# A change to a kernel

A Trainium2 kernel in raw Bass. Each change is traced through the code before it is run; then its result is given, and at the end why.

## The inputs

The reference program's inputs, by name, type and shape:

~~~text
L0_attn_a_x: float32 [2, 2048, 512]
L0_attn_a_W_rvk: float32 [1536, 512]
L0_attn_a_W_out: float32 [512, 512]
L0_attn_a_time_decay: float32 [512]
L0_attn_a_time_first: float32 [512]
L0_attn_b_in_proj_w: float32 [2048, 512]
L0_attn_b_conv_w: float32 [1024, 1, 4]
L0_attn_b_conv_b: float32 [1024]
L0_attn_b_x_proj_w: float32 [160, 1024]
L0_attn_b_dt_proj_w: float32 [1024, 128]
L0_attn_b_dt_proj_b: float32 [1024]
L0_attn_b_A_log: float32 [1024, 16]
L0_attn_b_D_param: float32 [1024]
L0_attn_b_out_proj_w: float32 [512, 1024]
L0_ffn_lut: float32 [16]
L0_ffn_gate_idx: int32 [1376, 512]
L0_ffn_up_idx: int32 [1376, 512]
L0_ffn_down_idx: int32 [512, 1376]
~~~

## The kernel

This version passes the check below. Parts that the changes do not touch are left out, as marked.

~~~python
from contextlib import ExitStack
import concourse.bass as bass
from concourse import mybir
ALU = mybir.AluOpType
ACT = mybir.ActivationFunctionType
F32 = mybir.dt.float32
I32 = mybir.dt.int32
P = 128
# ... lines 9 to 14 stand in the diff
TURN_AT = 6
G_SILU = (2, 5)
F1_EVAC = 8
F1_SILU = (13, 16, 19, 22, 25, 27)
F2_STAT = 2
F2_NORM = 27
F1_RES = 35
# ... lines 22 to 27 stand in the diff
def hybrid_block_kernel(
    nc, x, w_rvk, w_out, decay, first, idx, lut, w_in, conv_w, conv_b, w_x, w_dt, b_dt, a_log, d_skip, w_o, inner, out
):
    N, H = x.shape
    KH = H // P
    NC = N // CH
    SEQ = NC // 2
    E = w_in.shape[1] // 2
    ME = E // P
    S = a_log.shape[2]
    R = w_dt.shape[0]
    KC = conv_w.shape[2]
    IN = inner
    MI = -(-IN // P)
# ... lines 42 to 45 left out
    NP = (MI + 1) // 2
    NE = S * ME // 2
# ... lines 48 to 55 left out
    with ExitStack() as ctx:
        sem = lambda name: ctx.enter_context(nc.semaphore(name))
        def buf(stack, name, shape, dt=F32):
            return stack.enter_context(nc.sbuf_tensor(name, [P] + shape, dt))
        wffn = buf(ctx, "wffn", [WF])
        wg = wffn[:, 0:GU].rearrange("p (k n) -> p k n", k=KH)
        wu = wffn[:, GU:2 * GU].rearrange("p (k n) -> p k n", k=KH)
        wd = wffn[:, 2 * GU:WF].rearrange("p (k n) -> p k n", k=MI)
        ident = buf(ctx, "ident", [P])
        keep = buf(ctx, "keep", [NC + 1])
        floor = buf(ctx, "floor", [NC + 1])
        mhalf = buf(ctx, "mhalf", [TT])
        bnst = buf(ctx, "bnst", [TT, 6])
        mv = buf(ctx, "mv", [TT, 2])
# ... lines 70 to 75 stand in the diff
        par_loaded = sem("par_loaded")
        x_loaded = [sem(f"x_loaded{s}") for s in range(2)]
        xr_loaded = sem("xr_loaded")
        x1_stored = sem("x1_stored")
        idx_loaded = [sem(f"idx_loaded{h}") for h in range(2)]
        dec_ready = sem("dec_ready")
        dec_step = sem("dec_step")
        dec_stored = [sem(f"dec_stored{h}") for h in range(2)]
        a_stat, a_var, a_veps, a_rstd, a_xn = sem("a_stat"), sem("a_var"), sem("a_veps"), sem("a_rstd"), sem("a_xn")
        a_tr, a_xnT, a_rvk, a_evac = sem("a_tr"), sem("a_xnT"), sem("a_rvk"), sem("a_evac")
        a_carry, a_o, a_do, a_ko, a_eo, a_ek = sem("a_carry"), sem("a_o"), sem("a_do"), sem("a_ko"), sem("a_eo"), sem("a_ek")
        a_q, a_ln, a_lse, a_kl = sem("a_q"), sem("a_ln"), sem("a_lse"), sem("a_kl")
        a_new, a_beta, a_old, a_nv, a_s = sem("a_new"), sem("a_beta"), sem("a_old"), sem("a_nv"), sem("a_s")
        a_mix, a_y, a_out, a_resid = sem("a_mix"), sem("a_y"), sem("a_out"), sem("a_resid")
        with ExitStack() as pa:
# ... lines 91 to 132 left out
            def _(sp):
# ... lines 134 to 142 left out
                def store_piece(q, h, more):
# ... lines 144 to 146 left out
                    sp.dma_start(wffn[:, bass.ds(q * DEC, w)], nA[h][:, 0:w].bitcast(F32)).then_inc(dec_stored[h], 16)
                    if more:
                        sp.dma_start(ix[h][:], idx[:, bass.ds((q + 2) * DEC, DEC)]).then_inc(idx_loaded[h], 16)
                def step(c, s, more_x, more_d, more_idx, back):
# ... lines 151 to 154 left out
                    if back:
# ... lines 156 to 161 left out
                    if back:
# ... lines 163 to 187 left out
            def _(pool):
# ... lines 189 to 194 left out
                def root(g):
                    pool.wait_ge(a_veps, g + 1)
                    nc.gpsimd.tensor_tensor(rstd[:], veps[:], mhalf[:], ALU.pow).then_inc(a_rstd, 1)
                def outputs(c, s):
                    pool.wait_ge(a_s, KH * (c + 1))
                    nc.gpsimd.tensor_tensor(MX[:], vv[s][:], sX[:, :, 0:CH], ALU.subtract).then_inc(a_mix, 1)
                    pool.wait_ge(a_mix, 3 * c + 1)
                    nc.gpsimd.tensor_tensor(MX[:], MX[:], BT[:], ALU.mult).then_inc(a_mix, 1)
                    pool.wait_ge(a_mix, 3 * c + 2)
                    nc.gpsimd.tensor_tensor(MX[:], MX[:], sX[:, :, 0:CH], ALU.add).then_inc(a_mix, 1)
                    pool.wait_ge(a_mix, 3 * c + 3)
                    pool.wait_ge(a_out, c)
                    nc.gpsimd.tensor_tensor(yT[:], MX[:], sg[s][:], ALU.mult).then_inc(a_y, 1)
                def step(c, s, front, back):
                    if not back:
                        root(0)
                        root(1)
                    if back:
                        pool.wait_ge(a_o, KH * (c + 1))
                        nc.gpsimd.tensor_tensor(EO[:], oX[:, :, 0:CH], oX[:, :, 1:CH + 1], ALU.subtract).then_inc(a_do, 1)
# ... lines 215 to 221 left out
                        nc.gpsimd.tensor_tensor(NV[:], EK[:], vv[s][:], ALU.mult).then_inc(a_nv, 1)
                        nc.gpsimd.tensor_scalar(EO[:], EK[:], -1.0, 1.0, ALU.mult, ALU.add).then_inc(a_old, 1)
# ... lines 224 to 226 left out
            def _(act):
                N_ = nc.scalar
                act.wait_ge(par_loaded, 80)
                N_.activation(ndec[:], dec[:], ACT.Exp).then_inc(setup_step, 1)
                def step(c, s, front, back):
                    f, sf = c + 1, 1 - s
                    if not back:
                        act.wait_ge(a_tr, 1)
                        N_.activation(xnT[:], trP[:], ACT.Copy).then_inc(a_xnT, 1)
                    if back:
                        N_.preload_act_table_set("natural_log_exp_and_others")
                        act.wait_ge(a_do, c + 1)
                        act.wait_ge(setup_step, 3)
                        for m in range(KH):
                            N_.activation(EO[:, m, :], EO[:, m, :], ACT.Exp, bias=dec[:, m:m + 1]).then_inc(a_eo, 1)
                        act.wait_ge(a_ko, c + 1)
                        N_.activation(EK[:], EK[:], ACT.Exp).then_inc(a_ek, 1)
                    if front:
                        act.wait_ge(a_kl, least(f - 1))
                        for h in range(2):
                            act.wait_ge(a_rvk, 6 * f + h + 1)
                            N_.activation(kk[sf][:, 2 * h:2 * h + 2, :], rvkP[h][:], ACT.Copy).then_inc(a_evac, 1)
                    if back:
                        act.wait_ge(a_q, KH * (c + 1))
                        N_.activation(EK[:], qX[:, :, 1:CH + 1], ACT.Ln).then_inc(a_ln, 1)
                        act.wait_ge(a_kl, c + 1)
                        act.wait_ge(a_mix, least(3 * c - 1))
                        for m in range(KH):
                            N_.activation(BT[:, m, :], EO[:, m, :], ACT.Sigmoid, bias=fst[:, m:m + 1]).then_inc(a_beta, 1)
                        for m in range(KH):
                            N_.activation(EK[:, m, :], EO[:, m, :], ACT.Sigmoid, bias=ndec[:, m:m + 1]).then_inc(a_new, 1)
                    if front:
                        act.wait_ge(a_y, least(f - 1))
                        for h in range(2):
                            act.wait_ge(a_rvk, 6 * f + 3 + h)
                            N_.activation(sg[sf][:, 2 * h:2 * h + 2, :], rvkP[(2 + h) % 3][:], ACT.Sigmoid).then_inc(a_evac, 1)
                        act.wait_ge(a_mix, least(3 * f - 5))
                        for h in range(2):
                            act.wait_ge(a_rvk, 6 * f + 5 + h)
                            N_.activation(vv[sf][:, 2 * h:2 * h + 2, :], rvkP[1 + h][:], ACT.Copy).then_inc(a_evac, 1)
                        if not (isinstance(c, int) and c == NC - 2):
                            act.wait_ge(a_tr, f + 2)
                            N_.activation(xnT[:], trP[:], ACT.Copy).then_inc(a_xnT, 1)
                steps_a(step, act)
            @block.tensor
            def _(pe):
# ... lines 273 to 289 left out
                def step(c, s, front, back):
                    f = c + 1
                    if not back:
                        turn(0)
                    if front:
                        pe.wait_ge(a_xnT, f + 1)
                        for u, (part, h) in enumerate(((2, 0), (2, 1), (0, 0), (0, 1), (1, 0), (1, 1))):
                            if u == 4 and back and not (isinstance(c, int) and c == 0):
# ... lines 298 to 311 left out
            def _(dve):
                V = nc.vector
                V.memset(keep[:], 1.0)
# ... lines 315 to 319 left out
                V.memset(keep[:, 0:NC:SEQ], 0.0)
                V.memset(floor[:, 0:NC:SEQ], FLOOR)
                V.tensor_scalar(dec[:], ndec[:], -1.0, None, ALU.mult).then_inc(setup_step, 1)
# ... lines 323 to 360 left out
                def resid(c):
                    dve.wait_ge(a_out, c + 1)
                    dve.wait_ge(xr_loaded, 16 * (c + 1))
                    V.tensor_tensor(XR[:].rearrange("p t d -> p (t d)"), trP[:].rearrange("p a n -> p (a n)"),
                                    XR[:].rearrange("p t d -> p (t d)"), ALU.add).then_inc(a_resid, 1)
                def stats(g, s):
# ... lines 367 to 371 left out
                    for t in range(TT):
                        V.bn_aggr(mv[:, t, :], bnst[:, t, :]).then_inc(a_var, 1)
                    dve.wait_ge(a_var, TT * (g + 1))
                    V.tensor_scalar(veps[:], mv[:, :, 1], EPS, None, ALU.add).then_inc(a_veps, 1)
                def norm(g, s):
                    dve.wait_ge(a_rstd, g + 1)
                    dve.wait_ge(a_tr, g)
                    for t in range(TT):
                        V.tensor_scalar(xn[:, t, :], X[s][:, t, :], mv[:, t, 0:1], rstd[:, t:t + 1],
                                        ALU.subtract, ALU.mult).then_inc(a_xn, 1)
                def step(c, s, front, back):
                    if not back:
                        stats(0, 0)
                        norm(0, 0)
                        stats(1, 1)
                        decode(0, 0, 0)
                        norm(1, 1)
                        decode(1, 1, 0)
                        decode(2, 0, 1)
                    if back:
                        k_, l_ = keep[:, bass.ds(c, 1)], floor[:, bass.ds(c, 1)]
                        dve.wait_ge(a_do, c)
                        dve.wait_ge(a_kl, c)
                        V.tensor_scalar(oX[:, :, 0:1], oX[:, :, CH:CH + 1], k_, l_, ALU.mult, ALU.add).then_inc(a_carry, 1)
                        V.tensor_scalar(lX[:, :, 0:1], lX[:, :, CH:CH + 1], k_, l_, ALU.mult, ALU.add).then_inc(a_carry, 1)
                        dve.wait_ge(a_ln, c)
                        V.tensor_scalar(qX[:, :, 0:1], qX[:, :, CH:CH + 1], k_, None, ALU.mult).then_inc(a_carry, 1)
                        dve.wait_ge(a_evac, 6 * c + 2)
                        dve.wait_ge(a_carry, 4 * c + 3)
                        for m in range(KH):
                            V.tensor_tensor_scan(oX[:, m, 1:CH + 1], dec[:, m:m + 1].to_broadcast([P, CH]), kk[s][:, m, :],
                                                 oX[:, m, 0:1], ALU.add, ALU.max).then_inc(a_o, 1)
                        dve.wait_ge(a_o, KH * (c + 1))
                        V.tensor_tensor(EK[:], kk[s][:], oX[:, :, 1:CH + 1], ALU.subtract).then_inc(a_ko, 1)
# ... lines 406 to 409 left out
                        for m in range(KH):
                            V.tensor_tensor_scan(qX[:, m, 1:CH + 1], EO[:, m, :], EK[:, m, :], qX[:, m, 0:1], ALU.mult, ALU.add).then_inc(a_q, 1)
                        more = front and not (isinstance(c, int) and c == NC - 2)
                        if more:
                            stats(c + 2, s)
                        dve.wait_ge(a_ln, c + 1)
                        V.tensor_tensor(lX[:, :, 1:CH + 1], EK[:], oX[:, :, 1:CH + 1], ALU.add).then_inc(a_lse, 1)
                        dve.wait_ge(a_lse, c + 1)
                        V.tensor_tensor(EO[:], kk[s][:], lX[:, :, 0:CH], ALU.subtract).then_inc(a_kl, 1)
# ... lines 419 to 422 left out
                        if more:
                            norm(c + 2, s)
                        dve.wait_ge(a_mix, 3 * c)
                        V.tensor_scalar(sX[:, :, 0:1], sX[:, :, CH:CH + 1], k_, None, ALU.mult).then_inc(a_carry, 1)
                        dve.wait_ge(a_old, c + 1)
                        dve.wait_ge(a_nv, c + 1)
                        dve.wait_ge(a_carry, 4 * (c + 1))
                        for m in range(KH):
                            V.tensor_tensor_scan(sX[:, m, 1:CH + 1], EO[:, m, :], NV[:, m, :], sX[:, m, 0:1], ALU.mult, ALU.add).then_inc(a_s, 1)
                steps_a(step, dve)
                resid(NC - 1)
        win = buf(ctx, "win", [KH, 2 * E])
        wx = buf(ctx, "wx", [ME, R + 2 * S])
        wdt = buf(ctx, "wdt", [E])
        wo = buf(ctx, "wo", [ME, H])
# ... lines 438 to 443 stand in the diff
        X3 = buf(ctx, "X3", [TT, H])
        nrm = buf(ctx, "nrm", [TT, H])
        nT = buf(ctx, "nT", [KH, CH])
        hT = buf(ctx, "hT", [MI, CH])
        U = buf(ctx, "U", [ME, CH])
        delta = buf(ctx, "delta", [ME, CH])
        yacc = buf(ctx, "yacc", [ME, CH])
        sgm = buf(ctx, "sgm", [ME, CH])
        bcS = buf(ctx, "bcS", [CH])
        dtl = buf(ctx, "dtl", [CH])
        xext = [buf(ctx, f"xext{s}", [2, CH + KC - 1]) for s in range(2)]
        cc = buf(ctx, "cc", [ME, KC - 1])
        hc = buf(ctx, "hc", [S, ME])
        BC = [buf(ctx, f"BC{s}", [2, CH]) for s in range(3)]
        dBu = [buf(ctx, f"dBu{s}", [2, CH]) for s in range(4)]
        prod = [buf(ctx, f"prod{s}", [2, CH]) for s in range(2)]
        W = [ctx.enter_context(nc.psum_tensor(f"W{s}", [P, 4, CH], F32)) for s in range(2)]
        D = ctx.enter_context(nc.psum_tensor("D", [P, ME, CH], F32))
        wts_loaded, small_loaded = sem("wts_loaded"), sem("small_loaded")
        b_setup = sem("b_setup")
# ... lines 464 to 477 stand in the diff
            return ("F1", 1) if isinstance(i, int) and i == 0 else ("F1", i + 2)
        def late(i):
            return ("F1", 2) if isinstance(i, int) and i == 0 else ("F2", i - 1)
        norms, ffns, loads = [("F1", 0), ("M", 0)], [("F1", 0)], [("x1", 0)]
        for i in range(NC):
            norms += [early(i)] * (i + 2 < NC) + [late(i)] + [("M", i + 1)] * (i + 1 < NC)
            ffns += [early(i)] * (i + 2 < NC) + [late(i)]
            loads += [("x1", i + 2)] * (i + 2 < NC) + [("x2", i + 1)] * (0 < i < NC - 1)
        norms, ffns = norms + [("F2", NC - 1)], ffns + [("F2", NC - 1)]
        def number(order, kind, chunk):
            if isinstance(chunk, int):
                return order.index((kind, chunk))
            lo = {"F1": 3, "F2": 0, "M": 2, "x1": 3, "x2": 2}[kind]
            at = [order.index((kind, n)) for n in range(lo, lo + NC - 3)]
            step = at[1] - at[0]
            assert at == list(range(at[0], at[-1] + 1, step))
            return chunk * step + (at[0] - lo * step)
        norm_no = lambda kind, chunk: number(norms, kind, chunk)
        ffn_no = lambda kind, chunk: number(ffns, kind, chunk)
# ... lines 497 to 503 left out
        def places(f1):
            if f1:
                return dict(norm=F2_NORM, evac=F2_EVAC, silu=F2_SILU, res=F2_RES, m_stat=M_STAT, m_norm=M_NORM, m_evac=NE)
            return dict(norm=F2_STAT + 1, evac=F1_EVAC + 2, silu=[e + 3 for e in F1_SILU], res=F1_RES + 3,
                        m_stat=F1_RES - 6, m_norm=F1_RES - 4, m_evac=F1_RES + 7)
        SIDE_0, SIDE_EARLY, SIDE_LAST = 1, 0, 0
        def side_late(f1):
            return 1 - SIDE_EARLY if f1 else SIDE_EARLY
        def pool_pairs(f1):
            return 3 if f1 else 2
        def steps_less(i):
            return max(i - (NC - 2), 0) if isinstance(i, int) else 0
        def pool_sums(i):
            return S * (3 * i - steps_less(i))
        def dve_sums(i):
            return S * (i + steps_less(i))
        def rows(p):
            return [(m, LAST if m == MI - 1 else P) for m in (2 * p, 2 * p + 1) if m < MI]
        with nc.Block() as block:
            @block.sync
            def _(sp):
                sp.dma_start(XM[:], x1_d[0]).then_inc(xm_loaded, 16)
                for t, d in ((A, a_log), (cw, conv_w), (cb, conv_b), (bdt, b_dt), (dsk, d_skip)):
                    sp.dma_start(t[:], d).then_inc(small_loaded, 16)
                sp.dma_start(X3[:], x1_d[1]).then_inc(x3_loaded, 16)
# ... lines 529 to 532 left out
                def keep_x2(i, rows_):
                    sp.wait_ge(f_res, ffn_no("F1", i) + 1)
                    sp.wait_ge(small_loaded, 80)
                    sp.dma_start(x2_d[i], rows_[:]).then_inc(x2_stored, 16)
                def load_x2(i, stored):
                    sp.wait_ge(x2_stored, 16 * stored)
                    sp.wait_ge(small_loaded, 80)
                    sp.dma_start(XM[:], x2_d[i]).then_inc(xm_loaded, 16)
                def step(i, back, f1, more):
                    if f1:
                        sp.wait_ge(n_done, TT * (norm_no("M", i) + 1))
                        sp.wait_ge(small_loaded, 80)
                        sp.dma_start(XM[:], x1_d[i + 2]).then_inc(xm_loaded, 16)
                    elif more:
                        sp.wait_ge(n_done, TT * (norm_no("M", i) + 1))
                        load_x2(i + 1, NC)
                    sp.wait_ge(m_bcS, i + 1)
                    sp.wait_ge(small_loaded, 80)
                    sp.dma_start(bc_d[i].rearrange("a n t -> (a n) t"), bcS[0:2 * S, :]).then_inc(bc_stored, 16)
                    sp.wait_ge(bc_stored, 16 * (i + 1))
                    sp.wait_ge(small_loaded, 80)
                    for n in range(S):
                        if n >= 3:
                            sp.wait_ge(s_prod, NE * i + 4 * (n - 2))
                            sp.wait_ge(small_loaded, 80)
                        sp.dma_start(BC[n % 3][:], bc_d[i][:, n, :].partition_broadcast(P)).then_inc(bc_loaded[n % 3], 16)
                        if n == 10 and f1:
                            if back:
                                keep_x2(i + 2, XM)
                            else:
                                keep_x2(1, X3)
                        if n == 12 and f1 and back:
                            load_x2(i + 1, i + 3)
                    if not back:
                        keep_x2(2, XM)
                        sp.wait_ge(n_done, TT * (norm_no("M", 1) + 1))
                        sp.wait_ge(x2_stored, 16 * 3)
                    if back:
                        sp.wait_ge(f_res, ffn_no("F2", i - 1) + 1)
                        sp.wait_ge(small_loaded, 80)
                        sp.dma_start(out_t[i - 1], X3[:]).then_inc(out_stored, 16)
                        sp.wait_ge(out_stored, 16 * i)
                        sp.wait_ge(small_loaded, 80)
                    sp.dma_start(X3[:], x2_d[i]).then_inc(x3_loaded, 16)
                keep_x2(0, XM)
                sp.wait_ge(x2_stored, 16)
                steps_b(step, sp)
                sp.wait_ge(f_res, ffn_no("F2", NC - 1) + 1)
                sp.dma_start(out_t[NC - 1], X3[:]).then_inc(out_stored, 16)
                sp.wait_ge(out_stored, 16 * NC)
            @block.gpsimd
            def _(pool):
                def root(L):
                    pool.wait_ge(n_veps, L + 1)
                    pool.wait_ge(n_done, TT * L)
                    nc.gpsimd.tensor_tensor(rstd[:], veps[:], mhalf[:], ALU.pow).then_inc(n_rstd, 1)
                def step(i, back, f1, more):
                    at = places(f1)
                    if f1:
                        root(norm_no(*early(i)))
                    def outer(e):
                        n, j = divmod(e, 4)
# ... lines 595 to 599 left out
                        else:
                            pool.wait_ge(s_scan, 2 * NE * i + 2 * (e - 3))
                        nc.gpsimd.tensor_tensor(dBu[e % 4][:], U[:, 2 * j:2 * j + 2, :], BC[slot][:, 0:1, :].to_broadcast([P, 2, CH]),
                                                ALU.mult).then_inc(s_dBu, 1)
                    def add(e):
                        n, j = divmod(e, 4)
                        r = pool_pairs(f1) * n + j
                        pool.wait_ge(s_prod, NE * i + e + 1)
                        if r == 0:
                            pool.wait_ge(m_skip, ME * (i + 1))
                        if n:
                            pool.wait_ge(s_acc, pool_sums(i) + r - pool_pairs(f1) + 1)
                        y = yacc[:, 2 * j:2 * j + 2, :]
                        nc.gpsimd.tensor_tensor(y, y, prod[r % 2][:], ALU.add).then_inc(s_acc, 1)
                    for e in range(4):
                        outer(e)
                    for e in range(NE):
                        if e + 4 < NE:
                            outer(e + 4)
                        if e % 4 < pool_pairs(f1):
                            add(e)
                        if e == F2_STAT:
                            root(norm_no(*late(i)))
                        if more and e == at["m_stat"]:
                            root(norm_no("M", i + 1))
                for L in range(2):
                    root(L)
                steps_b(step, pool)
                root(norm_no("F2", NC - 1))
            @block.scalar
            def _(act):
                N_ = nc.scalar
                def evac(L, side):
                    act.wait_ge(n_tr, L + 1)
                    N_.activation(nT[:], W[side][:], ACT.Copy).then_inc(n_T, 1)
                def silu(F, L, p, side):
                    act.wait_ge(f_gu, NP * F + p + 1)
                    if p < 2:
                        act.wait_ge(n_tr, L + 1)
                    else:
                        act.wait_ge(f_h, NP * F + p - 1)
                    r = rows(p)
# ... lines 642 to 647 stand in the diff
                        act.wait_ge(m_cc, 4 * i + max(q - 1, 0))
                        act.wait_ge(m_conv, 24 * i + 6 * max(q - 1, 0))
                        src = W[q // 2]
                        a = 2 * (q % 2)
                        N_.activation(xext[q % 2][:, :, KC - 1:], src[:, a:a + 2, :], ACT.Copy).then_inc(m_ext, 1)
                        act.wait_ge(s_dBu, NE * i)
                        for h in range(2):
                            m = 2 * q + h
                            N_.activation(U[:, m, :], src[:, a + h, :], ACT.Identity, bias=cb[:, m:m + 1],
                                          scale=cw[:, m, KC - 1:KC]).then_inc(m_tap, 1)
                        for z in (q - 1, q) if q % 2 else ():
                            act.wait_ge(m_conv, 24 * i + 6 * (z + 1))
                            N_.activation(U[:, 2 * z:2 * z + 2, :], U[:, 2 * z:2 * z + 2, :], ACT.Silu).then_inc(m_u, 1)
                    act.wait_ge(m_dt, i + 1)
                    N_.activation(dtl[:], W[0][:, 0, :], ACT.Copy).then_inc(m_dtl, 1)
                    act.wait_ge(m_bc, i + 1)
                    act.wait_ge(bc_stored, 16 * i)
                    N_.activation(bcS[0:2 * S, :], W[0][0:2 * S, 2, :], ACT.Copy).then_inc(m_bcS, 1)
                    N_.preload_act_table_set("natural_log_exp_and_others")
                    act.wait_ge(m_u, 4 * (i + 1))
                    act.wait_ge(m_y, 2 * i)
# ... lines 669 to 695 stand in the diff
                                act.wait_ge(m_out, TT * i)
                                N_.activation(sgm[:, 4 * h:4 * h + 4, :], W[h][:], ACT.Silu).then_inc(m_sg, 1)
                        if f1 and e == F1_EVAC:
                            evac(norm_no(*early(i)), SIDE_EARLY)
                        if e == at["evac"]:
                            evac(norm_no(*late(i)), side_late(f1))
                        for p in range(NP):
                            if f1 and e == F1_SILU[p]:
                                silu(ffn_no(*early(i)), norm_no(*early(i)), p, SIDE_EARLY)
                            if e == at["silu"][p]:
# ... lines 706 to 719 stand in the diff
            @block.tensor
            def _(pe):
                T_ = nc.tensor
                def chain(dst, terms):
                    for n, (lhsT, rhs) in enumerate(terms):
                        last = T_.matmul(dst, lhsT, rhs, start=(n == 0), stop=(n == len(terms) - 1))
                    return last
                def turn(L, side):
                    pe.wait_ge(n_done, TT * (L + 1))
                    for k in range(KH):
                        for t in range(TT):
                            last = T_.transpose(W[side][:, k, t * P:(t + 1) * P], nrm[:, t, k * P:(k + 1) * P], ident[:])
                    last.then_inc(n_tr, 1)
                def ffn(F, L, side, free, then=None):
                    for p in range(NP):
                        Wp = W[(side + p) % 2]
                        if p == 0:
                            pe.wait_ge(n_T, L + 1)
                        elif p == 1 and free:
                            pe.wait_ge(*free)
                        elif p > 1:
                            pe.wait_ge(f_h, NP * F + p - 1)
# ... lines 742 to 745 left out
                    pe.wait_ge(f_h, NP * F + NP - 1)
# ... lines 747 to 752 left out
                    pe.wait_ge(f_h, NP * F + NP)
# ... lines 754 to 759 left out
                def project(i, t, k0=0, k1=ME):
                    pe.wait_ge(m_y, 2 * (i + 1))
                    o = W[1][:].rearrange("p (t a) n -> p t (a n)", t=TT)
                    for k in range(k0, k1):
                        last = T_.matmul(o[:, t, :], sgm[:, k, t * P:(t + 1) * P], wo[:, k, :], start=(k == 0), stop=(k == ME - 1))
                    if k1 == ME:
                        last.then_inc(m_out, 1)
                def first_product(i, free, h_free):
                    pe.wait_ge(n_T, norm_no("M", i) + 1)
# ... lines 769 to 774 left out
                def step(i, back, f1, more):
                    for q in range(ME // 2):
                        if back and q == 2:
                            pe.wait_ge(m_tap, ME * (i + 1))
                            project(i - 1, 0, 0, FILL)
                        pe.wait_ge(m_u, 4 * i + q + 1)
                        for k in (2 * q, 2 * q + 1):
                            dt = T_.matmul(W[0][:, 0, :], wx[:, k, 0:R], U[:, k, :], start=(k == 0), stop=(k == ME - 1))
                        if q == ME // 2 - 1:
                            dt.then_inc(m_dt, 1)
                        for k in (2 * q, 2 * q + 1):
# ... lines 786 to 791 stand in the diff
                        if m % 2:
                            last.then_inc(m_dp, 1)
                    if back:
                        project(i - 1, 0, FILL)
                        project(i - 1, 1)
                    pe.wait_ge(m_bcS, i + 1)
                    for h in range(2):
                        if h == 1:
                            pe.wait_ge(m_res, i)
                        for m in range(4 * h, 4 * h + 4):
                            last = chain(W[h][:, m % 4, :], [(win[:, k, E + m * P:E + (m + 1) * P], nT[:, k, :]) for k in range(KH)])
                        last.then_inc(m_g, 1)
                    mamba = norm_no("M", i + 1) if more else None
                    F, L = ffn_no(*late(i)), norm_no(*late(i))
                    pe.wait_ge(m_sg, 2 * i + 1)
                    if f1:
                        E_, L_ = ffn_no(*early(i)), norm_no(*early(i))
                        turn(L_, SIDE_EARLY)
                        ffn(E_, L_, SIDE_EARLY, (m_sg, 2 * i + 2), L)
                        ffn(F, L, 1 - SIDE_EARLY, (f_res, E_ + 1), mamba)
                    else:
                        turn(L, SIDE_EARLY)
                        ffn(F, L, SIDE_EARLY, (m_sg, 2 * i + 2), mamba)
                    if more:
                        first_product(i + 1, (f_res, F + 1), side_late(f1))
# ... lines 817 to 822 left out
                F = ffn_no("F2", NC - 2)
                pe.wait_ge(f_h, NP * (F + 1))
                for t in range(TT):
                    project(NC - 1, t)
                pe.wait_ge(f_res, F + 1)
                turn(norm_no("F2", NC - 1), SIDE_LAST)
                ffn(F + 1, norm_no("F2", NC - 1), SIDE_LAST, (m_res, NC))
            @block.vector
            def _(dve):
                V = nc.vector
                def alone(semaphore, count):
                    dve.wait_ge(semaphore, count)
                    V.memset(tick[:], 0.0)
                def stats(L, rows_):
                    dve.wait_ge(n_done, TT * L)
                    for t in range(TT):
                        V.bn_stats(bnst[:, t, :], rows_[:, t, :]).then_inc(n_stat, 1)
                    alone(n_stat, TT * (L + 1))
                    for t in range(TT):
# ... lines 842 to 852 stand in the diff
                        dve.wait_ge(f_out, F)
                    r = rows(p)
                    n, w = r[0][1], len(r)
                    V.tensor_tensor(hT[0:n, 2 * p:2 * p + w, :], nrm[0:n, p % 2, 0:w * CH].rearrange("p (a t) -> p a t", a=w),
                                    W[(side + p) % 2][0:n, 2:2 + w, :], ALU.mult).then_inc(f_h, 1)
                def resid(ready, count, rows_, done, side):
                    dve.wait_ge(ready, count)
                    V.tensor_tensor(rows_[:].rearrange("p t d -> p (t d)"), W[side][:].rearrange("p a n -> p (a n)"),
                                    rows_[:].rearrange("p t d -> p (t d)"), ALU.add).then_inc(done, 1)
                def gate_y(i):
                    dve.wait_ge(s_acc, pool_sums(i + 1))
                    dve.wait_ge(s_prod, NE * (i + 1))
                    dve.wait_ge(m_sg, 2 * (i + 1))
                    for h in range(2):
                        g = sgm[:, 4 * h:4 * h + 4, :]
                        V.tensor_tensor(g, yacc[:, 4 * h:4 * h + 4, :], g, ALU.mult).then_inc(m_y, 1)
                def out_resid(i):
                    dve.wait_ge(x3_loaded, 16 * (i + 2))
                    resid(m_out, TT * (i + 1), X3, m_res, 1)
                def conv(i, q):
# ... lines 873 to 877 left out
                    dve.wait_ge(m_tap, ME * i + 2 * q + 2)
                    dve.wait_ge(m_in, 4 * i + q + 1)
                    for k in range(KC - 1):
                        for h in range(2):
# ... lines 882 to 884 left out
                            V.scalar_tensor_tensor(U[:, m, :], x_[:, h, k:k + CH], cw[:, m, k:k + 1], U[:, m, :],
                                                   ALU.mult, ALU.add).then_inc(m_conv, 1)
                    V.tensor_scalar(cq, x_[:, :, CH:CH + KC - 1], keep[:, bass.ds(i + 1, 1)], None, ALU.mult).then_inc(m_cc, 1)
                def step(i, back, f1, more):
                    at = places(f1)
                    for q in range(ME // 2):
                        conv(i, q)
                    if f1:
                        if back:
                            dve.wait_ge(xm_loaded, 16 * (load_no("x1", i + 2) + 1))
                        else:
# ... lines 896 to 912 stand in the diff
                        V.tensor_tensor(U[:, pair, :], U[:, pair, :], delta[:, pair, :], ALU.mult).then_inc(m_du, 1)
                    if back:
                        out_resid(i - 1)
# ... lines 916 to 930 stand in the diff
                        c_ = BC[n % 3][:, 1:2, :].to_broadcast([P, 2, CH])
# ... lines 932 to 940 stand in the diff
                        pair, mine = slice(2 * j, 2 * j + 2), 4 - pool_pairs(f1)
                        dve.wait_ge(m_skip, ME * (i + 1))
                        dve.wait_ge(s_prod, NE * i + e - 3)
                        dve.wait_ge(s_hC, dve_sums(i) + mine * n + j - pool_pairs(f1) + 1)
                        V.tensor_tensor(yacc[:, pair, :], D[:, pair, :], yacc[:, pair, :], ALU.add).then_inc(s_prod, 1)
                    for e in range(NE + 4):
                        j = e % 4
                        if e < NE:
                            scan(e, 2 * j)
                        if 1 <= e <= NE:
                            save(e - 1)
                        if e < NE:
                            scan(e, 2 * j + 1)
                        if 2 <= e <= NE + 1 and (e - 2) % 4 >= pool_pairs(f1):
                            add(e - 2)
                        if 1 <= e <= NE:
                            times_c(e - 1)
                        if e == NE + 1:
                            gate_y(i)
                        late_rows = X3 if back else XM
                        if e == F2_STAT:
                            if back:
                                dve.wait_ge(m_res, i)
                            else:
# ... lines 965 to 975 stand in the diff
                            if e == at["silu"][p] + MULT:
                                gated(ffn_no(*late(i)), p, side_late(f1))
                        if f1 and e == F1_RES:
                            resid(f_out, ffn_no(*early(i)) + 1, early_rows, f_res, SIDE_EARLY)
                        if e == at["res"]:
                            resid(f_out, ffn_no(*late(i)) + 1, late_rows, f_res, side_late(f1))
                        if more and e == at["m_stat"]:
                            if back:
                                dve.wait_ge(xm_loaded, 16 * (load_no("x2", i + 1) + 1))
                            else:
# ... lines 986 to 1014 stand in the diff
    return nc
def kernel(**a):
    import numpy as np
    import concourse.bacc as bacc
    from concourse.bass_utils import run_bass_kernel_spmd
    ffn, mamba, rwkv = "L0_ffn_", "L0_attn_b_", "L0_attn_a_"
    x = np.asarray(a[rwkv + "x"])
    B, T, H = x.shape
    def columns(v):
# ... lines 1024 to 1056 left out
~~~

## The check

Each version is built for the chip and then run in the instruction-level simulator with its race detector on. The run must end, and the outputs must be finite and agree with the reference within bounds. A version can fail by a data race, a semaphore race, a deadlock, NaN or inf, wrong values, a read of memory that it has not written, or a refusal by the build. The simulator fills memory that was never written with NaN and refuses most reads of bytes that still belong to an earlier tile.

## Change 1, to the kernel above

~~~diff
--- before.py
+++ after.py
@@ -9,6 +9,7 @@
 CH = 256
 TT = CH // P
 EPS = 1e-5
+CAP = 16.0
 FLOOR = -1e38
 DEC = 512
 FILL = 4
@@ -22,6 +23,8 @@
 F2_EVAC = 36
 F2_SILU = (40, 43, 46, 49, 52, 54)
 MULT = -1
+F1_NORM = 0
+AHEAD = 3
 M_STAT = 55
 M_NORM = 57
 F2_RES = 61
@@ -70,6 +73,7 @@
         veps = buf(ctx, "veps", [TT])
         tick = buf(ctx, "tick", [1])
         rstd = buf(ctx, "rstd", [TT])
+        nmr = buf(ctx, "nmr", [TT])
         const_ready = sem("const_ready")
         ident_zero = sem("ident_zero")
         setup_step = sem("setup_step")
@@ -438,6 +442,8 @@
         cw = buf(ctx, "cw", [ME, KC])
         cb = buf(ctx, "cb", [ME])
         bdt = buf(ctx, "bdt", [ME])
+        cap = buf(ctx, "cap", [1])
+        bcap = buf(ctx, "bcap", [ME])
         dsk = buf(ctx, "dsk", [ME])
         A = buf(ctx, "A", [ME, S])
         XM = buf(ctx, "XM", [TT, H])
@@ -464,14 +470,14 @@
         xm_loaded, x2_stored, x3_loaded, out_stored = sem("xm_loaded"), sem("x2_stored"), sem("x3_loaded"), sem("out_stored")
         bc_stored = sem("bc_stored")
         bc_loaded = [sem(f"bc_loaded{s}") for s in range(3)]
-        n_stat, n_var, n_veps, n_rstd, n_done = sem("n_stat"), sem("n_var"), sem("n_veps"), sem("n_rstd"), sem("n_done")
+        n_stat, n_var, n_veps, n_rstd, n_nmr, n_done = sem("n_stat"), sem("n_var"), sem("n_veps"), sem("n_rstd"), sem("n_nmr"), sem("n_done")
         n_tr, n_T = sem("n_tr"), sem("n_T")
         f_gu, f_silu, f_h, f_out, f_res = sem("f_gu"), sem("f_silu"), sem("f_h"), sem("f_out"), sem("f_res")
         m_x, m_ext, m_tap, m_in, m_conv, m_cc = sem("m_x"), sem("m_ext"), sem("m_tap"), sem("m_in"), sem("m_conv"), sem("m_cc")
         m_u, m_skip, m_g, m_sg, m_bc, m_bcS = sem("m_u"), sem("m_skip"), sem("m_g"), sem("m_sg"), sem("m_bc"), sem("m_bcS")
-        m_dt, m_dtl, m_dp, m_abs, m_relu = sem("m_dt"), sem("m_dtl"), sem("m_dp"), sem("m_abs"), sem("m_relu")
+        m_dt, m_dtl, m_dp, m_below = sem("m_dt"), sem("m_dtl"), sem("m_dp"), sem("m_below")
         m_exp, m_ln, m_delta, m_du = sem("m_exp"), sem("m_ln"), sem("m_delta"), sem("m_du")
-        s_dA, s_dBu, s_scan, s_hc = sem("s_dA"), sem("s_dBu"), sem("s_scan"), sem("s_hc")
+        s_dA, s_dBu, s_scan, s_hz, s_ha, s_hd = sem("s_dA"), sem("s_dBu"), sem("s_scan"), sem("s_hz"), sem("s_ha"), sem("s_hd")
         s_prod, s_hC, s_acc = sem("s_prod"), sem("s_hC"), sem("s_acc")
         m_y, m_out, m_res = sem("m_y"), sem("m_out"), sem("m_res")
         def early(i):
@@ -642,6 +648,11 @@
                     w = len(r) * CH
                     N_.activation(nrm[0:r[0][1], p % 2, 0:w], W[(side + p) % 2][0:r[0][1], 0:len(r), :].rearrange("p a t -> p (a t)"),
                                   ACT.Silu).then_inc(f_silu, 1)
+                def norm(L, rows_):
+                    act.wait_ge(n_nmr, L + 1)
+                    for t in range(TT):
+                        N_.activation(nrm[:, t, :], rows_[:, t, :], ACT.Identity, bias=nmr[:, t:t + 1],
+                                      scale=rstd[:, t:t + 1]).then_inc(n_done, 1)
                 def step(i, back, f1, more):
                     for q in range(ME // 2):
                         act.wait_ge(m_x, 2 * i + q // 2 + 1)
@@ -669,27 +680,49 @@
                     for m in range(ME):
                         N_.activation(yacc[:, m, :], U[:, m, :], ACT.Identity, scale=dsk[:, m:m + 1]).then_inc(m_skip, 1)
                     act.wait_ge(s_scan, 2 * NE * i)
+                    if f1:
+                        act.wait_ge(n_tr, norm_no("M", i) + 1)
                     at = places(f1)
                     for k in range(ME // 2 + 2):
                         if k < 4:
                             act.wait_ge(m_dp, 4 * i + k + 1)
                             for h in range(2):
                                 m = 2 * k + h
-                                N_.activation(dBu[k][:, h, :], D[:, m, :], ACT.Abs, bias=bdt[:, m:m + 1]).then_inc(m_abs, 1)
+                                N_.activation(dBu[k][:, h, :], D[:, m, :], ACT.Relu, bias=bcap[:, m:m + 1], scale=-1.0).then_inc(m_below, 1)
                         if 1 <= k < 5:
-                            act.wait_ge(m_abs, ME * i + 2 * k)
-                            N_.activation(dBu[k - 1][:], dBu[k - 1][:], ACT.Exp, scale=-1.0).then_inc(m_exp, 1)
+                            act.wait_ge(m_below, ME * i + 2 * k)
+                            N_.activation(dBu[k - 1][:], dBu[k - 1][:], ACT.Exp, bias=cap[:], scale=-1.0).then_inc(m_exp, 1)
                         if k >= 2:
                             act.wait_ge(m_exp, 4 * i + k - 1)
                             N_.activation(dBu[k - 2][:], dBu[k - 2][:], ACT.Ln, bias=1.0).then_inc(m_ln, 1)
+                    early_rows, late_rows = (XM, X3) if back else (X3, XM)
+                    mamba_rows = XM if back else X3
+                    def save(e):
+                        n, j = divmod(e, 4)
+                        if j < pool_pairs(f1):
+                            act.wait_ge(s_prod, NE * i + e + 1)
+                            N_.activation(hc[:, n, 2 * j:2 * j + 2], D[:, 2 * j:2 * j + 2, CH - 1], ACT.Copy).then_inc(s_ha, 1)
                     for e in range(NE):
                         n, j = divmod(e, 4)
                         if e >= 4:
                             act.wait_ge(s_prod, NE * i + e - 3)
+                            save(e - 4)
+                            act.wait_ge(s_ha, pool_sums(i) + pool_pairs(f1) * (n - 1) + min(j + 1, pool_pairs(f1)))
                         else:
                             act.wait_ge(m_delta, 4 * i + e + 1)
                         for m in (2 * j, 2 * j + 1):
                             N_.activation(D[:, m, :], delta[:, m, :], ACT.Exp, scale=A[:, m, n:n + 1]).then_inc(s_dA, 1)
+                        if f1 and e == F1_NORM:
+                            norm(norm_no(*early(i)), early_rows)
+                        if e == at["norm"] + AHEAD:
+                            if f1:
+                                act.wait_ge(f_h, NP * (ffn_no(*early(i)) + 1))
+                            else:
+                                act.wait_ge(n_tr, norm_no("M", i) + 1)
+                            norm(norm_no(*late(i)), late_rows)
+                        if more and e == at["m_norm"] + AHEAD:
+                            act.wait_ge(f_h, NP * (ffn_no(*late(i)) + 1))
+                            norm(norm_no("M", i + 1), mamba_rows)
                         for h in range(2):
                             if e == G_SILU[h]:
                                 act.wait_ge(m_g, 2 * i + h + 1)
@@ -706,14 +739,20 @@
                                 silu(ffn_no(*late(i)), norm_no(*late(i)), p, side_late(f1))
                         if more and e == min(at["m_evac"], NE - 1):
                             evac(norm_no("M", i + 1), 1 - side_late(f1))
+                    for e in range(NE - 4, NE):
+                        save(e)
                 act.wait_ge(small_loaded, 80)
                 N_.activation(A[:], A[:], ACT.Exp).then_inc(b_setup, 1)
+                norm(0, XM)
                 evac(0, SIDE_0)
                 for p in range(NP):
                     silu(0, 0, p, SIDE_0)
+                act.wait_ge(f_h, NP)
+                norm(1, XM)
                 evac(1, 1 - SIDE_0)
-                act.wait_ge(b_setup, 3)
+                act.wait_ge(b_setup, 5)
                 steps_b(step, act)
+                norm(norm_no("F2", NC - 1), X3)
                 evac(norm_no("F2", NC - 1), SIDE_LAST)
                 for p in range(NP):
                     silu(ffn_no("F2", NC - 1), norm_no("F2", NC - 1), p, SIDE_LAST)
@@ -786,6 +825,7 @@
                             bc = T_.matmul(W[0][0:2 * S, 2, :], wx[:, k, R:R + 2 * S], U[:, k, :], start=(k == 0), stop=(k == ME - 1))
                     bc.then_inc(m_bc, 1)
                     pe.wait_ge(s_prod, NE * i)
+                    pe.wait_ge(s_ha, pool_sums(i))
                     pe.wait_ge(m_dtl, i + 1)
                     for m in range(ME):
                         last = chain(D[:, m, :], [(wdt[:, m * P:(m + 1) * P], dtl[:])])
@@ -842,11 +882,9 @@
                         V.bn_aggr(mv[:, t, :], bnst[:, t, :]).then_inc(n_var, 1)
                     dve.wait_ge(n_var, TT * (L + 1))
                     V.tensor_scalar(veps[:], mv[:, :, 1], EPS, None, ALU.add).then_inc(n_veps, 1)
-                def norm(L, rows_):
+                def shift(L):
                     dve.wait_ge(n_rstd, L + 1)
-                    for t in range(TT):
-                        V.tensor_scalar(nrm[:, t, :], rows_[:, t, :], mv[:, t, 0:1], rstd[:, t:t + 1],
-                                        ALU.subtract, ALU.mult).then_inc(n_done, 1)
+                    V.scalar_tensor_tensor(nmr[:], mv[:, :, 0], -1.0, rstd[:], ALU.mult, ALU.mult).then_inc(n_nmr, 1)
                 def gated(F, p, side):
                     dve.wait_ge(f_silu, NP * F + p + 1)
                     if p == 0:
@@ -896,17 +934,17 @@
                             dve.wait_ge(x3_loaded, 16)
                         early_rows = XM if back else X3
                         stats(norm_no(*early(i)), early_rows)
-                        dve.wait_ge(n_tr, norm_no("M", i) + 1)
-                        norm(norm_no(*early(i)), early_rows)
-                    dve.wait_ge(s_dA, 2 * NE * i)
-                    for m in range(ME):
-                        dve.wait_ge(m_abs, ME * i + m + 2 - m % 2)
-                        V.tensor_scalar(delta[:, m, :], D[:, m, :], bdt[:, m:m + 1], 0.0, ALU.add, ALU.max).then_inc(m_relu, 1)
+                        shift(norm_no(*early(i)))
+                    dve.wait_ge(s_ha, pool_sums(i))
+                    dve.wait_ge(s_hd, dve_sums(i))
+                    V.tensor_scalar(hc[:], hc[:], keep[:, bass.ds(i, 1)], None, ALU.mult).then_inc(s_hz, 1)
                     for j in range(ME // 2):
                         pair = slice(2 * j, 2 * j + 2)
                         dve.wait_ge(m_ln, 4 * i + j + 1)
-                        dve.wait_ge(m_relu, ME * i + 2 * (j + 1))
-                        V.tensor_tensor(delta[:, pair, :], delta[:, pair, :], dBu[j][:], ALU.add).then_inc(m_delta, 1)
+                        for h in range(2):
+                            m = 2 * j + h
+                            step_ = V.scalar_tensor_tensor(delta[:, m, :], D[:, m, :], bdt[:, m:m + 1], dBu[j][:, h, :], ALU.add, ALU.max)
+                        step_.then_inc(m_delta, 1)
                         dve.wait_ge(m_skip, ME * (i + 1))
                         dve.wait_ge(m_bc, i + 1)
                         dve.wait_ge(m_delta, 4 * i + j + 1)
@@ -916,15 +954,15 @@
                     def scan(e, m):
                         dve.wait_ge(s_dA, 2 * NE * i + 2 * e + 2)
                         dve.wait_ge(s_dBu, NE * i + e + 1)
-                        dve.wait_ge(s_hc, NE * i)
+                        dve.wait_ge(s_hz, i + 1)
                         n = e // 4
                         V.tensor_tensor_scan(D[:, m, :], D[:, m, :], dBu[e % 4][:, m % 2, :], hc[:, n, m:m + 1],
                                              ALU.mult, ALU.add).then_inc(s_scan, 1)
                     def save(e):
                         n, j = divmod(e, 4)
-                        dve.wait_ge(s_scan, 2 * NE * i + 2 * e + 2)
-                        V.tensor_scalar(hc[:, n, 2 * j:2 * j + 2], D[:, 2 * j:2 * j + 2, CH - 1], keep[:, bass.ds(i + 1, 1)], None,
-                                        ALU.mult).then_inc(s_hc, 1)
+                        if j >= pool_pairs(f1):
+                            dve.wait_ge(s_scan, 2 * NE * i + 2 * e + 2)
+                            V.tensor_copy(hc[:, n, 2 * j:2 * j + 2], D[:, 2 * j:2 * j + 2, CH - 1]).then_inc(s_hd, 1)
                     def times_c(e):
                         n, j = divmod(e, 4)
                         h_, r = D[:, 2 * j:2 * j + 2, :], pool_pairs(f1) * n + j
@@ -932,9 +970,10 @@
                         dve.wait_ge(bc_loaded[n % 3], 16 * ((6 if n % 3 == 0 else 5) * i + n // 3 + 1))
                         if j < pool_pairs(f1):
                             dve.wait_ge(s_acc, pool_sums(i) + max(r - 1, 0))
+                            dve.wait_ge(s_scan, 2 * NE * i + 2 * e + 2)
                             V.tensor_tensor(prod[r % 2][:], h_, c_, ALU.mult).then_inc(s_prod, 1)
                         else:
-                            dve.wait_ge(s_hc, NE * i + e + 1)
+                            dve.wait_ge(s_hd, dve_sums(i) + (4 - pool_pairs(f1)) * n + j - pool_pairs(f1) + 1)
                             V.tensor_tensor(h_, h_, c_, ALU.mult).then_inc(s_hC, 1)
                     def add(e):
                         n, j = divmod(e, 4)
@@ -965,11 +1004,7 @@
                                 dve.wait_ge(xm_loaded, 16 * (load_no("x1", 2) + 1))
                             stats(norm_no(*late(i)), late_rows)
                         if e == at["norm"]:
-                            if f1:
-                                dve.wait_ge(f_h, NP * (ffn_no(*early(i)) + 1))
-                            else:
-                                dve.wait_ge(n_tr, norm_no("M", i) + 1)
-                            norm(norm_no(*late(i)), late_rows)
+                            shift(norm_no(*late(i)))
                         for p in range(NP):
                             if f1 and e == F1_SILU[p] + MULT:
                                 gated(ffn_no(*early(i)), p, SIDE_EARLY)
@@ -986,29 +1021,29 @@
                                 dve.wait_ge(f_res, ffn_no(*early(i)) + 1)
                             stats(norm_no("M", i + 1), XM if back else X3)
                         if more and e == at["m_norm"]:
-                            dve.wait_ge(f_h, NP * (ffn_no(*late(i)) + 1))
-                            norm(norm_no("M", i + 1), XM if back else X3)
+                            shift(norm_no("M", i + 1))
                 V.memset(hc[:], 0.0)
                 V.memset(cc[:], 0.0).then_inc(b_setup, 1)
                 dve.wait_ge(b_setup, 2)
                 V.tensor_scalar(A[:], A[:], -1.0, None, ALU.mult).then_inc(b_setup, 1)
+                V.memset(cap[:], CAP).then_inc(b_setup, 1)
+                dve.wait_ge(small_loaded, 80)
+                V.tensor_scalar(bcap[:], bdt[:], -1.0, CAP, ALU.mult, ALU.add).then_inc(b_setup, 1)
                 dve.wait_ge(xm_loaded, 16)
                 stats(0, XM)
-                norm(0, XM)
+                shift(0)
                 for p in range(NP):
                     gated(0, p, SIDE_0)
                 resid(f_out, 1, XM, f_res, SIDE_0)
-                dve.wait_ge(f_h, NP)
                 dve.wait_ge(f_res, 1)
                 stats(1, XM)
-                norm(1, XM)
+                shift(1)
                 steps_b(step, dve)
                 out_resid(NC - 1)
                 L, F = norm_no("F2", NC - 1), ffn_no("F2", NC - 1)
                 dve.wait_ge(m_res, NC)
-                dve.wait_ge(f_h, NP * F)
                 stats(L, X3)
-                norm(L, X3)
+                shift(L)
                 for p in range(NP):
                     gated(F, p, SIDE_LAST)
                 resid(f_out, F + 1, X3, f_res, SIDE_LAST)
~~~

### Trace

1. The diff, in order.
 - Constants `CAP`, `F1_NORM = 0`, `AHEAD = 3`.
 - Buffers `nmr` [TT], `cap` [1], `bcap` [ME].
 - Semaphores: `n_nmr`, `m_below`, `s_hz`, `s_ha`, `s_hd` come; `m_abs`, `m_relu`, `s_hc` go.
 - ACT: a new `norm` writes `nrm`; softplus becomes Relu/Exp/Ln over `dBu`; a new `save` copies D to `hc`; setup and tail get norms; `b_setup` is awaited at 5.
 - PE: an `s_ha` wait before D is rewritten.
 - DVE: `norm` becomes `shift`; delta becomes one add-max; `hc` is masked once per step; `save` covers only its own pairs; `times_c` waits change; setup builds `cap` and `bcap`; several `f_h`, `n_tr` and `s_dA` waits go.

2. Space and legality. `nmr`, `cap` and `bcap` need 8 + 4 + 32 bytes per partition before padding; the full total cannot be formed. Semaphores grow by two net. The delta instruction has one PSUM tensor (`D`), one SBUF tensor (`dBu`) and a [P,1] scalar; the Trainium skill's PSUM page allows VectorE one PSUM tensor input. ACT may read `D` for `hc`. These operands are legal.

3. New constants. `cap` is a DVE memset and `bcap` follows `dve.wait_ge(small_loaded, 80)`, five loads of 16. `b_setup` receives ACT's exp, the `cc` memset, the A negation, `cap` and `bcap`: 5, matching `act.wait_ge(b_setup, 5)`. DVE's wait at 2 can be met only by the ACT exp plus `cc`, because the other three come after it on DVE. No ambiguity.

4. Softplus. With z = D + bdt, Relu gives max(16 - z, 0), Exp with bias 16 and scale -1 gives exp(min(z,16)), and Ln with bias 1 gives log(1 + that). The maximum with z restores large z. The largest exp is about 8.9e6, so no overflow. For z = 20 the log is 16 and the result is 20. Values hold.

5. Is `delta` rewritten while the previous step's ACT exps still read it, now that `dve.wait_ge(s_dA, 2 * NE * i)` is gone? DVE's last scan of step i-1, e = 63, waited `s_dA` at 2·NE·(i-1) + 128 = 2·NE·i. DVE has already seen that count.

6. D at softplus. A pair is 2·256·4 = 2 KiB, one bank. DVE reads bank j only after `m_ln` 4i+j+1; ACT's Relu read of bank j is then finished. ACT's exp at e < 4 waits `m_delta` 4i+e+1, posted by the second of the two DVE operations. Can the first still be reading? The PSUM page states VectorE's queue is strict FIFO, and the Vector page has the next operation held for the drain, so the second's completion covers the first. Pool's first writes of `dBu` have their deciding wait in omitted lines; the diff leaves them unchanged, and the printed `m_du` increment follows the delta read.

7. `hc` saves with NE = 64, S = 16. For f1, pairs j = 0..2 are ACT's. At e = 4, ACT waits `s_prod` NE·i+1, copies pair 0 into `hc[:, 0, 0:2]`, then waits `s_ha` at pool_sums(i) + 0 + 1 before writing D pair 0. At e = 7 (j = 3) there is no copy; the wait is 3, already reached. At e = 63, n = 15: 3·14 + 3 = 45, and saves through e = 59 number 45. The last four come after the loop and bring 48 = 3·16. With two pairs: 2·14 + 2 = 30, then 32. `pool_sums(NC-1)` is S·(3(NC-1) - 1), matching one earlier two-pair step.

8. Does the ACT read collide with DVE in bank j? After product e, DVE next touches bank j at scan e+4, which needs `s_dA` for e+4, issued after that copy finished. `s_prod` itself follows the scan, since `times_c` waits `s_scan` 2·NE·i + 2e + 2. For DVE's pairs, `times_c` overwrites D only after `s_hd` reaches its own copy. At the step boundary PE waits `s_prod` NE·i and `s_ha` pool_sums(i) before refilling D. Ordered.

9. Masking. `V.tensor_scalar(hc[:], hc[:], keep[:, i])` waits both save counters and scans wait `s_hz` i+1. Masking by `keep[i]` at the start of step i replaces masking by `keep[i]` in the saves of step i-1: the same factor. At i = 0 `hc` is zero already from the memset. Reset at SEQ is retained.

10. Norm state. `shift(L)` reads `mv` and `rstd` and writes `nmr`, after `n_rstd` L+1. `root(L)` waits `n_done` TT·L, so ACT has finished reading the older `nmr` and `rstd`. `stats(L)` waits the same count before touching `mv`. ACT reads rows after `n_nmr`, hence after the loads that DVE awaited. Row choices agree on both engines: XM/X3 when back, X3/XM otherwise. SP reloads XM only after `n_done` for M, which now means ACT's read has ended.

11. Overwrites of `nrm`. Early waits `n_tr` for M(i); f1 late waits early's full `f_h`; non-f1 late waits `n_tr`; M waits late's `f_h`; setup's second waits `f_h` NP. The tail lost `dve.wait_ge(f_h, NP * F)`. Can PE or DVE still be using `nrm`? PE waits `f_h` NP·(F+1) for the previous FFN before the last project, that leads to `m_out`, `m_res` NC, stats, `n_nmr`. The chain covers it.

12. Circular waits. At f1 e = 0 ACT's norm needs early stats and root, all before DVE's scans. DVE's `stats(late)` at e = 2 then needs that `n_done`: available. ACT's late norm at e = 30 needs `shift` at DVE 27 and gating at 26, while ACT needs only `s_prod` 27. For M, ACT 60 needs shift 57 and gating 53; evac is at 63, after the e = 63 exps. Non-f1: late norm 6, evac 10; M norm 34, gating 29, evac 42. In the setup, A's exp precedes norm(0), so DVE's `b_setup` wait is met. At the step end, `save(62)` needs DVE's product 62, which waits on nothing ACT issues later. No cycle appears in the printed lines.

13. Weighing. No fault survived. The riskiest new access is ACT's read of `D[:, 2j:2j+2, CH-1]` beside DVE and PE; `s_prod` before it and the `s_ha` waits after it, on ACT and PE, close it. Omitted lines leave a little doubt. The forecast is a pass.

Verdict before the run: it passes the check (chance of passing: 86 in 100).

### Result

The version passed the check. It also gave the right result on a Trainium2 chip.

## Why change 1 passed

A near version failed with a data race:

~~~text
PsumBankConflict: PSUM bank conflict (core 0): Activation READ(D) and the earlier DVE READ(D) both use PSUM bank 4, partitions 0-31, and nothing orders them: the earlier instruction is DVE instruction #1268 and engine Activation is only synchronized with DVE instructions through #1265.
Prior Instruction I-8207 : DVE TensorTensor wait:S[s_scan]>=2 out=[dt.float32@prod0_set:[[512, 128], [1, 512]]] in=[dt.float32@D_set:[[2048, 128], [1, 512]], dt.float32@BC0_set+256:[[512, 128], [0, 2], [1, 256]]] op=AluOpType.mult  update:S[s_prod]++1
[cut]
~~~

From that version to this one:

~~~diff
--- before.py
+++ after.py
@@ -701,5 +701,5 @@
                         n, j = divmod(e, 4)
                         if j < pool_pairs(f1):
-                            act.wait_ge(s_scan, 2 * NE * i + 2 * e + 2)
+                            act.wait_ge(s_prod, NE * i + e + 1)
                             N_.activation(hc[:, n, 2 * j:2 * j + 2], D[:, 2 * j:2 * j + 2, CH - 1], ACT.Copy).then_inc(s_ha, 1)
                     for e in range(NE):
@@ -707,4 +707,5 @@
                         if e >= 4:
                             act.wait_ge(s_prod, NE * i + e - 3)
+                            save(e - 4)
                             act.wait_ge(s_ha, pool_sums(i) + pool_pairs(f1) * (n - 1) + min(j + 1, pool_pairs(f1)))
                         else:
@@ -712,6 +713,4 @@
                         for m in (2 * j, 2 * j + 1):
                             N_.activation(D[:, m, :], delta[:, m, :], ACT.Exp, scale=A[:, m, n:n + 1]).then_inc(s_dA, 1)
-                        if e >= 3:
-                            save(e - 3)
                         if f1 and e == F1_NORM:
                             norm(norm_no(*early(i)), early_rows)
@@ -741,5 +740,5 @@
                         if more and e == min(at["m_evac"], NE - 1):
                             evac(norm_no("M", i + 1), 1 - side_late(f1))
-                    for e in range(NE - 3, NE):
+                    for e in range(NE - 4, NE):
                         save(e)
                 act.wait_ge(small_loaded, 80)
~~~

The place most easily broken is the new ACT copy of the carried state, `N_.activation(hc[:, n, 2 * j:2 * j + 2], D[:, 2 * j:2 * j + 2, CH - 1], ACT.Copy)`. It reads the PSUM bank that DVE's `times_c` reads in `V.tensor_tensor(prod[r % 2][:], h_, c_, ALU.mult).then_inc(s_prod, 1)`. Both only read, yet two engines on one bank conflict. The message reports that, and the Trainium skill's PSUM page says a ScalarE read with a VectorE read raises the error.

The near version's copy waited `s_scan` at `2 * NE * i + 2 * e + 2`. That count is 2 for pair 0 of step 0, and the product named in the message waits `S[s_scan]>=2` too. The same count releases both. The message shows Activation synchronized with DVE through #1265 while the product is #1268; the ACT read is likely `save(0)`.

This version waits `act.wait_ge(s_prod, NE * i + e + 1)`. DVE posts `s_prod` in order of e, since `add(e - 2)` precedes `times_c(e - 1)`, so the count means product e has finished. Afterwards DVE returns to the bank only at scan e+4, whose `s_dA` follows the copy on ACT's queue, or after PE's refill, which waits `s_ha` at `pool_sums(i)`. The near version on a chip: not run.

The trace in hindsight. The forecast was right. Steps 7 and 8 decided it: `s_prod` before the copy, then `s_dA` and `s_ha` after it. Step 8 asked the exact question of the near version's message, though it did not say that two reads suffice, and step 7 used the count without checking that `s_prod` is posted in order of e; the code confirms it.

Step 6 is false in "the Vector page has the next operation held for the drain": that page holds an operation only when start quadrants differ and lets an unheld one start earlier; these operands all start in quadrant 0. Its conclusion does not need it, as the queue is in order.

Step 6 also rested on left-out lines for Pool's first `dBu` writes; the pass settles that for the simulator.

Step 10 is false in "SP reloads XM only after `n_done` for M": the reload `load_x2(i + 1, i + 3)` at `n == 12` waits `x2_stored` instead. It is still safe, because that store waits `f_res` of the early FFN, which comes after ACT's early norm has read XM.

To carry over. When a PSUM read moves to another engine, check it against every other engine's access to the same bank, reads included: a wait on the producer does not order it against a second reader that the same count releases.
